# A change to a kernel

A Trainium2 kernel in raw Bass. Each change is traced through the code before it is run; then its result is given, and at the end why.

## The inputs

From the reference program:

~~~python
kernel_name = 'mk_adj_ffn_d2_adj_r2_33fd1d'
~~~

The reference program's inputs, by name, type and shape:

~~~text
x: float32 [128, 64, 128]
adj: float32 [128, 64, 64]
L0_gnn_weight: float32 [128, 128]
L0_gnn_bias: float32 [128]
L0_ffn_ln1_w: float32 [128]
L0_ffn_ln2_w: float32 [128]
L0_ffn_wq: float32 [128, 128]
L0_ffn_wk: float32 [64, 128]
L0_ffn_wv: float32 [64, 128]
L0_ffn_wo: float32 [128, 128]
L0_ffn_router_w: float32 [8, 128]
L0_ffn_w1: float32 [8, 341, 128]
L0_ffn_w2: float32 [8, 128, 341]
L0_ffn_w3: float32 [8, 341, 128]
L1_gnn_weight: float32 [128, 128]
L1_gnn_bias: float32 [128]
L1_ffn_router_w1: float32 [128, 64]
L1_ffn_router_b1: float32 [64]
L1_ffn_router_w2: float32 [64, 6]
L1_ffn_router_b2: float32 [6]
L1_ffn_expert_w1: float32 [6, 128, 128]
L1_ffn_expert_b1: float32 [6, 128]
L1_ffn_expert_w2: float32 [6, 128, 128]
L1_ffn_expert_b2: float32 [6, 128]
L1_ffn_expert_w3: float32 [6, 128, 128]
L1_ffn_expert_b3: float32 [6, 128]
~~~

## The kernel

This version passes the check below. Parts that the changes do not touch are left out, as marked.

~~~python
from contextlib import ExitStack
import numpy as np
import concourse.bass as bass
from concourse import mybir
P = 128
NB, NN, C = 128, 64, 128
TOK = NB * NN
TG = 4
GT = TG * P
NG = TOK // GT
GR = GT // NN
NH, HD = 4, 32
# ... lines 13 to 15 left out
NE1, RH = 6, 64
# ... lines 17 to 22 left out
C_ID, C_COS, C_SIN, C_MASK = 0, 128, 192, 256
# ... lines 24 to 27 left out
def constants():
# ... lines 29 to 34 left out
    c[:, C_COS:C_COS + NN] = np.tile(np.cos(emb).T, (NH, 1))
    c[:, C_SIN:C_SIN + NN] = np.tile((np.sin(emb) * sign).T, (NH, 1))
# ... lines 37 to 48 left out
        self.sem, self.names = sem, names.split()
    def at(self, name, g):
        return g * len(self.names) + (self.names.index(name) + 1)
# ... lines 52 to 55 left out
def exists(g):
    return not isinstance(g, int) or 0 <= g < NG
def build(nc, x, adj_t, gnn0_w, gnn0_b, ln1, ln2, wqkv, wo, router0, w13, w2, gnn1_w, gnn1_b,
# ... lines 59 to 62 left out
    V, S, T, G = nc.vector, nc.scalar, nc.tensor, nc.gpsimd
# ... lines 64 to 67 left out
    def first(g):
        return isinstance(g, int) and g == 0
    with ExitStack() as whole:
# ... lines 71 to 74 left out
        sb, sem = sb_in(whole), sem_in(whole)
        banks = [whole.enter_context(nc.psum_tensor(f"bank{i}", [P, 512], f32)) for i in range(8)]
# ... lines 77 to 93 left out
        with ExitStack() as ctx:
            sb, sem = sb_in(ctx), sem_in(ctx)
            f_all = sb("f_all", [P, NG * TG, C])
            gw, gb, wo_sb = sb("gw", [P, C]), sb("gb", [P, C]), sb("wo_sb", [P, C])
# ... lines 98 to 103 left out
            xn, adjt, tT, hp = (sb(n, [P, TG, C]) for n in ("xn", "adjt", "tT", "hp"))
# ... lines 105 to 119 left out
            lg, top, topi = sb("lg", [P, TG, 8]), sb("top", [P, TG, 8]), sb("topi", [P, TG, 8], u32)
# ... lines 121 to 129 left out
            ld_x, ld_adj, ld_w, ld_big, ld_w2 = (sem(n) for n in ("ld_x", "ld_adj", "ld_w", "ld_big", "ld_w2"))
            zeroed = sem("zeroed")
            dve_w, pool_w = sem("dve_w"), sem("pool_w")
            dve_t, pe_t = sem("dve_t"), sem("pe_t")
            B_DEG, B_GNNT, B_GNN, B_HT, B_V = 7, 1, 4, 5, 5
            B_PQ, B_PQS, B_PK, B_PKS = 3, 7, 2, 1
            B_PRT, B_Y = (2, 3), (0, 1)
            B_YT, B_WO, B_F2T, B_LOGITS, B_RANK = 3, 2, 2, 1, 0
# ... lines 138 to 143 left out
            router = Steps(sem("router"), "lg top dtop topi topf carb oh sel rk ohr slotf ssum slot keep car")
# ... lines 145 to 175 left out
            def pair(g, p):
                return (g // 2 + 1) * 16 if isinstance(g, int) else (g - p) * 8 + 16
            def stream(g, t):
                return base_all[:, bass.ds(g * TG + t, 1), :].rearrange("p o c -> p (o c)")
            with nc.Block() as block:
# ... lines 181 to 269 left out
                                pool.wait_ge(router.sem, router.at("lg", g - 1))
# ... lines 271 to 298 left out
                def _(act):
# ... lines 300 to 349 left out
                    def exp(g):
                        if g is not None:
# ... lines 352 to 354 left out
                            for t in range(TG):
                                for h in range(NH):
                                    last = S.activation(pr[:, t, h, :], sc[:, t, h, :], ACT.Exp, scale=SCALE,
                                                        bias=nmx[:, t * NH + h:t * NH + h + 1])
# ... lines 359 to 417 left out
                def _(dve):
# ... lines 419 to 473 left out
                    def x1_(g):
                        if g is not None:
                            dve.wait_ge(at["gnn"], g + 1)
                            V.tensor_tensor(base_all[:, bass.ds(g * TG, TG), :], banks[B_GNN][:, :].rearrange("p (t c) -> p t c", t=TG),
                                            base_all[:, bass.ds(g * TG, TG), :], ALU.add).then_inc(at["x1"], 1)
# ... lines 479 to 511 left out
                    def rope(g, dst, bank, col, projected, done, used):
                        if g is not None:
# ... lines 514 to 516 left out
                            V.tensor_tensor(dst[:, :].rearrange("p (g t) -> p g t", g=GR),
                                            banks[bank][:, :].rearrange("p (g t) -> p g t", g=GR),
                                            cst[:, col:col + NN].unsqueeze(1).broadcast_to([P, GR, NN]), ALU.mult).then_inc(done, 1)
# ... lines 520 to 564 left out
                    def f2_(g):
                        if g is not None:
# ... lines 567 to 571 left out
                            V.tensor_tensor(f2[:, :, :], banks[B_WO][:, :].rearrange("p (t c) -> p t c", t=TG),
                                            f_all[:, bass.ds(g * TG, TG), :], ALU.add).then_inc(at["f2"], 1)
                    def base(g):
                        if g is not None:
                            dve.wait_ge(at["f2"], g + 1)
                            V.tensor_tensor(base_all[:, bass.ds(g * TG, TG), :], f2[:, :, :], base_all[:, bass.ds(g * TG, TG), :], ALU.add).then_inc(at["base"], 1)
# ... lines 578 to 583 left out
                    def lg_(g):
                        if g is not None:
                            dve.wait_ge(at["rms"], g + 1)
                            dve.wait_ge(at["logits"], g + 1)
                            V.tensor_tensor(lg[:, :, :], banks[B_LOGITS][:, 0:TG * NN].rearrange("p (t e) -> p t e", t=TG)[:, :, 0:8],
                                            rr2[:, :].unsqueeze(2).broadcast_to([P, TG, 8]), ALU.mult).then_inc(router.sem, 1)
                    def top_(g):
                        if g is not None:
                            dve.wait_ge(router.sem, router.at("lg", g))
# ... lines 593 to 607 left out
                    def oh_(g):
                        if g is not None:
                            dve.wait_ge(router.sem, router.at("topf", g))
                            V.tensor_tensor(oh[:, :, :, :], topf[:, :, :].unsqueeze(3).broadcast_to([P, TG, 2, 8]),
                                            iota8.unsqueeze(1).unsqueeze(1).broadcast_to([P, TG, 2, 8]), ALU.is_equal).then_inc(router.sem, 1)
# ... lines 613 to 635 left out
                    def dtop_(g):
                        if g is not None:
# ... lines 638 to 640 left out
                            V.tensor_tensor(dtop[:, :, :], top[:, :, :], top[:, :, 0:1].broadcast_to([P, TG, 8]), ALU.subtract).then_inc(router.sem, 1)
# ... lines 642 to 654 left out
                    def gate(g):
                        if g is not None:
                            dve.wait_ge(at["rec"], g + 1)
                            V.tensor_tensor(gates_all[:, bass.ds(g, 1), :].rearrange("p o (t k) -> p (o t) k", k=2), etop[:, :, 0:2],
                                            rec[:, :].unsqueeze(2).broadcast_to([P, TG, 2]), ALU.mult).then_inc(at["gate"], 1)
                    def rk(g):
                        if g is not None:
                            dve.wait_ge(at["rank"], g + 1)
                            V.tensor_tensor(rank[:, :, :], banks[B_RANK][:, 0:TG * 8].rearrange("p (t e) -> p t e", t=TG),
                                            cst[:, C_BASE:C_BASE + 8].unsqueeze(1).broadcast_to([P, TG, 8]), ALU.add).then_inc(router.sem, 1)
                    def ohr_(g):
                        if g is not None:
                            dve.wait_ge(router.sem, router.at("rk", g))
                            V.tensor_tensor(ohr[:, :, :, :], oh[:, :, :, :], rank[:, :, :].unsqueeze(2).broadcast_to([P, TG, 2, 8]), ALU.mult).then_inc(router.sem, 1)
# ... lines 669 to 672 left out
                    def slot(g, p):
                        if g is not None:
                            dve.wait_ge(router.sem, router.at("slotf", g))
                            if has(g - 2):
                                dve.wait_ge(scattered[p], pair(g, p) * (2 * TG) - 16 * 2 * TG)
                            V.tensor_copy(slot_now0[p][:, :], slotf[:, :]).then_inc(router.sem, 1)
                            V.tensor_copy(slots_f[:, bass.ds(g, 1), :].rearrange("p o s -> p (o s)"), slotf[:, :]).then_inc(router.sem, 1)
# ... lines 680 to 745 left out
                def _(pe):
                    def deg_(g):
                        if g is not None:
                            if first(g):
                                pe.wait_ge(ld_w, 16 * 8)
                            pe.wait_ge(ld_adj, g * 32 + 32)
# ... lines 752 to 756 left out
                    def gnnT(g):
                        if g is not None:
                            pe.wait_ge(ld_adj, g * 32 + 32)
                            pe.wait_ge(at["xn"], g + 1)
# ... lines 761 to 768 left out
                    def gnn(g):
                        if g is not None:
# ... lines 771 to 773 left out
                            pe.wait_ge(at["tT"], g + 1)
# ... lines 775 to 894 left out
                    def logits(g):
                        if g is not None:
                            pe.wait_ge(at["f2Tc"], g + 1)
                            if exists(g + 2):
                                pe.wait_ge(at["tT"], g + 3)
# ... lines 900 to 921 left out
                    def warm7(g):
                        if exists(g - 1):
                            pe.wait_ge(router.sem, router.at("lg", g - 1))
                        elif exists(g + 1):
                            pe.wait_ge(at["tT"], g + 2)
# ... lines 927 to 995 left out
        with ExitStack() as ctx:
# ... lines 997 to 1000 left out
            prodT = sb("prodT", [P, 2, KC * P])
            ld = [sem(f"ld_slots{u}") for u in range(4)]
            st = [sem(f"st_slots{j}") for j in range(2)]
            padded, real = sem("padded"), sem("real_slots")
            pt = [sem(n) for n in ("pe_xT", "pe_h", "pe_prodT", "pe_y")]
            xT_done, h_done, prodT_done, y_done = pt
# ... lines 1007 to 1020 stand in the diff
            deg = [sb(f"deg{i}", [P, TG]) for i in range(2)]
            f3_hi = [sb(f"f3_hi{i}", [P, GT], f32r) for i in range(2)]
            f3_lo = [sb(f"f3_lo{i}", [P, GT], f32r) for i in range(2)]
            gateT = [sb(f"gateT{i}", [40, GT]) for i in range(2)]
            gateS = [sb(f"gateS{i}", [24, GT], f32r) for i in range(2)]
            gate_bc = [sb(f"gate_bc{i}", [P, NE1, GT]) for i in range(2)]
            ew1 = gate_bc[0][:, :, :].rearrange("p n t -> p (n t)")[:, 0:NE1 * C]
            x2a, x2, xn, xb, tT, f3, ob = (sb(n, [P, TG, C]) for n in ("x2a", "x2", "xn_c", "xb_c", "tT_c", "f3", "ob"))
            xscale = sb("xscale", [P, TG])
            upto = x2[:, :, :].rearrange("p t c -> p (t c)").rearrange("p (j e) -> p j e", e=8)
            work = x2a[:, :, :].rearrange("p t c -> p (t c)")
            below, reached, longer8 = work[:, 0:MB], work[:, MB:3 * MB].rearrange("p (n j) -> p n j", n=2), work[:, 192:320].rearrange("p (n a b) -> p n a b", n=2, a=8)
            passed, longer, order8, hit, hit_no = (work[:, 320 + n * 16:336 + n * 16].rearrange("p (n e) -> p n e", n=2) for n in range(5))
            row_no, n_passed, nth, exp_no, real_no, shift = (work[:, 400 + n * 2:402 + n * 2] for n in range(6))
            entry = work[:, 412:416].rearrange("p (r n) -> p r n", r=2)
            tabled, TABLE = sem("tabled"), 20
            tile_aT, tile_tT, tile_gnn = sem("tile_aT"), sem("tile_tT"), sem("tile_gnn")
# ... lines 1038 to 1044 stand in the diff
            rk, ohr, gate = sb("rk", [P, TG, 2]), sb("ohr_c", [P, TG, 2, 8]), sb("gate", [P, TG, C])
            h1 = [sb(f"h1_{i}", [P, GT]) for i in range(3)]
            h2 = [f[:, :, :].rearrange("p t c -> p (t c)") for f in flat] + [act1[:, :, :].rearrange("p u c -> p (u c)")[:, 0:GT]]
            h2g = [w[:, :, :].rearrange("p u c -> p (u c)")[:, 0:GT] for w in (xs, ys, prod)]
            oT = prodT[:, :, :].rearrange("p u c -> p (u c)")[:, 0:GT]
            spare, spare2 = sb("spare_c", [P, 1]), sb("spare_d", [P, 8])
            ld_w, ld_adj = sem("ld_w1"), [sem(f"ld_adj_c{i}") for i in range(2)]
            zeroed, prepared = sem("zeroed1"), sem("prepared")
# ... lines 1053 to 1060 stand in the diff
            FIRST_M, LAST_M = 0, "m5"
            DEEP = 6
            EVEN = DEEP + DEEP % 2
            at = signals(sem, "pick held add0 add1 st0 mv0 var0 rstd0 scale xn xb aT tT gnn x3 "
                              "st1 mv1 var1 rstd1 f3 f3T hi lo rh rhr logits "
                              "etop ep gateT gTc eb oTc oT ob")
            per = {n[0].rstrip("012345"): Steps(sem("per_" + n[0]), " ".join(n)) for n in (
# ... lines 1068 to 1070 left out
                ("rb0", "rb1", "rb2", "rb4", "rb3", "rb5"),
                ("m0", "m1", "m2", "m3", "m4", "m5"),
                ("c0", "c1", "c2", "c3", "c4", "c5"))}
            router = Steps(sem("router"), "lg top dtop z zr pk dp topi e1 topf rk0 oh rk1 ohr gate ghi glo")
            def reused(engine, by, n, g):
                if n >= 3:
                    engine.wait_ge(per[by].sem, per[by].at(f"{by}{n - 3}", g))
                elif has(g - 1):
                    engine.wait_ge(per[by].sem, per[by].at(f"{by}{n + 3}", g - 1))
            def quarter(k, u):
                return (k // 4 + 1) * 16 if isinstance(k, int) else (k - u) * 4 + 16
# ... lines 1082 to 1089 left out
            def filled(g):
                return min(8 * TG * (g + 1), NBLK) if isinstance(g, int) else NBLK
            def later(g, n):
                return None if isinstance(g, int) and g < n else g
            def live(k, back):
                return not isinstance(k, int) or 0 <= k - back < NBLK
# ... lines 1096 to 1110 left out
            def pair(g, p):
                return (g // 2 + 1) * 16 if isinstance(g, int) else (g - p) * 8 + 16
            def stream(g, t):
                return base_all[:, bass.ds(g * TG + t, 1), :].rearrange("p o c -> p (o c)")
            with nc.Block() as block:
                @block.sync
                def _(sp):
                    row_reg = nc.alloc_register(mybir.EngineType.SP, "row")
                    def row_of(k):
                        sp.reg_load(row_reg, table[0:1, 1, bass.ds(k, 1)])
                        return sp.snap(row_reg, min_val=0, max_val=ROWS - P)
                    def block_of(k, u):
                        if live(k, 0):
                            if isinstance(k, int) and k == 0:
                                sp.wait_ge(scattered[0], 16 * TG * NG)
                            if isinstance(k, int) and k < NE0:
                                value = sp.value_load(due[0:1, k:k + 1], min_val=16 * 2 * TG * (NG // 2 - 1), max_val=16 * TG * NG)
                                row = k * REG * P
                            else:
                                if isinstance(k, int) and k == NE0:
# ... lines 1131 to 1137 left out
                            if isinstance(k, int) and k < NE0:
                                sp.wait_ge(scattered[1], value)
                            sp.dma_start(xs[:, u, :], slots_in[bass.ds(row, P), :]).then_inc(ld[u], 16)
                        if live(k, 8) and u % 2 == 1:
                            sp.wait_ge(y_copied, k - 7)
                            sp.dma_start(slots_out[bass.ds((k - 9) * P, 2 * P), :].rearrange("(t p) c -> p t c", p=P),
# ... lines 1144 to 1156 stand in the diff
                            sp.dma_start(gates_dram[p], gateT[p][32:32 + NE1, :]).then_inc(gates_stored, 16)
                    def gld(g, p):
                        if g is not None:
                            if has(g - 2):
                                sp.wait_ge(per["m"].sem, per["m"].at(LAST_M, g - 2))
                            sp.wait_ge(gates_stored, g * 16 + 16)
                            sp.dma_start(gate_bc[p][:, :, :], gates_dram[p].partition_broadcast(P)).then_inc(gates_loaded[p], 16)
                    def store(g):
                        if g is not None:
                            sp.wait_ge(at["ob"], g + 1)
                            sp.dma_start(out[bass.ds(g * GT, GT), :].rearrange("(t p) c -> p t c", p=P), ob[:, :, :]).then_inc(stored, 16)
# ... lines 1168 to 1172 left out
                    def zero_rows(e):
                        row = sp.value_load(fill[0:1, e:e + 1], min_val=0, max_val=ROWS - P)
                        sp.dma_start(slots_in[bass.ds(row, P), :], zrow[:, :]).then_inc(zero_fill, 16)
                    def block_and_adj(k, u):
                        block_of(k, u)
                        if isinstance(k, int) and k in (3, 5):
                            zero_rows(k - 3)
                            zero_rows(k - 2)
                        if isinstance(k, int) and LOOPED < k <= LOOPED + 2:
# ... lines 1182 to 1184 left out
                    sp.wait_ge(stored, 16 * NG)
                @block.gpsimd
                def _(pool):
                    def last_group():
                        G.memset(prod[:, :, HIDP:KC * P], 0.0).then_inc(padded, 1)
                        for n in range(2 * TG):
# ... lines 1191 to 1208 stand in the diff
                        G.tensor_tensor(deg_all[:, :], deg_all[:, :], mhalf[:, :], ALU.pow).then_inc(prepared, 1)
                        pool.wait_ge(ld_w, 16 * NW)
                        for high, w in ((ew1_hi, ew1), (rw1_hi, rw1), (eb3_hi, eb3)):
                            G.tensor_copy(high[:, :], w[:, :]).then_inc(prepared, 1)
                        pool.wait_ge(prepared, 4)
                        for low, w, high in ((ew1_lo, ew1, ew1_hi), (rw1_lo, rw1, rw1_hi), (eb3_s, eb3, eb3_hi)):
                            G.tensor_tensor(low[:, :], w[:, :], high[:, :].bitcast(f32), ALU.subtract).then_inc(prepared, 1)
                        pool.wait_ge(prepared, 7)
                        G.tensor_copy(eb3_s[0:16, :], eb3_hi[0:16, :].bitcast(f32)).then_inc(prepared, 1)
                        pool.wait_ge(prepared, 8)
                    def gt(n, g, p):
                        if g is not None:
                            if n == 0:
                                if isinstance(g, int) and g < 5:
# ... lines 1223 to 1229 left out
                                G.tensor_tensor(spare[:, :], mhalf[:, 0:1], mhalf[:, 0:1], ALU.add).then_inc(at["held"], 1)
                            if isinstance(g, int) and g < 2:
                                pool.wait_ge(y_copied, 40 + 2 * n if g == 0 else 72 + 2 * n if n < 4 else LOOPED + 1 + n)
                            G.indirect_dma_start(out=rows[p][:, n, :], out_offset=None, in_=slots_out[0:filled(g) * P, :],
                                                 in_offset=bass.IndirectOffsetOnAxis(ap=slot_now[p][:, n:n + 1], axis=0),
                                                 bounds_check=filled(g) * P - 1).then_inc(gathered[p], 16)
                    def xb_(g):
                        if g is not None:
# ... lines 1238 to 1240 left out
                            G.tensor_tensor(xb[:, :, :], x2[:, :, :], gb[:, :].unsqueeze(1).broadcast_to([P, TG, C]), ALU.add).then_inc(at["xb"], 1)
                    def rstd0(g):
                        if g is not None:
# ... lines 1244 to 1246 left out
                            G.tensor_tensor(rs_a[:, :], var_a[:, :], mhalf[:, 0:TG], ALU.pow).then_inc(at["rstd0"], 1)
                    def rstd1(g):
                        if g is not None:
# ... lines 1250 to 1252 left out
                            G.tensor_tensor(rs_b[:, :], var_b[:, :], mhalf[:, 0:TG], ALU.pow).then_inc(at["rstd1"], 1)
# ... lines 1254 to 1271 left out
                def _(act):
                    S.preload_act_table(ACT.Silu)
                    for e in range(NE0 // 2, NE0):
                        row = act.value_load(fill[0:1, e:e + 1], min_val=0, max_val=ROWS - P)
                        act.dma_start(slots_in[bass.ds(row, P), :], zrow[:, :]).then_inc(zero_fill2, 16)
                    def block_of(k, u):
                        if live(k, 2):
# ... lines 1279 to 1281 left out
                            S.activation(act1[:, u % 2, :], banks[1 + u % 2][:, 0:HIDP], ACT.Silu).then_inc(silu_done, 1)
                        if live(k, 3):
# ... lines 1284 to 1286 left out
                            S.activation(prodT[:, (u - 3) % 2, :], banks[5 + (u - 3) % 2][:, 0:KC * P], ACT.Copy).then_inc(prodT_copied, 1)
                        if live(k, 0):
# ... lines 1289 to 1291 left out
                            S.activation(xT_hi[:, u % 2, :], banks[0][:, 0:P], ACT.Copy).then_inc(hi_done, 1)
                    def ra(n, g):
                        if g is not None:
                            act.wait_ge(per["a"].sem, per["a"].at(f"a{n}", g))
                            reused(act, "b", n, g)
                            S.activation(h1[n % 3][:, :], banks[B_A[n]][:, :], ACT.Relu, bias=eb1[:, n:n + 1]).then_inc(per["ra"].sem, 1)
                    def rb(n, g):
                        if g is not None:
                            act.wait_ge(per["b"].sem, per["b"].at(f"b{n}", g))
                            reused(act, "m", n, g)
                            S.activation(h2[n % 3][:, :], banks[B_B[n]][:, :], ACT.Relu, bias=eb2[:, n:n + 1]).then_inc(per["rb"].sem, 1)
                    def tT_(g):
                        if g is not None:
# ... lines 1305 to 1311 stand in the diff
                            if has(g - 2):
                                act.wait_ge(per["a"].sem, per["a"].at("a5", g - 2))
                            S.activation(f3_hi[p][:, :], banks[B_F3T][:, :], ACT.Copy).then_inc(at["hi"], 1)
                    def rhr(g):
                        if g is not None:
# ... lines 1317 to 1323 stand in the diff
                            if has(g - 1):
                                act.wait_ge(router.sem, router.at("pk", g - 1))
                            S.activation(etop[:, :, :], dtop[:, :, :], ACT.Exp).then_inc(at["etop"], 1)
                    def ep_(g):
                        if g is not None:
                            act.wait_ge(router.sem, router.at("dp", g))
                            if has(g - 1):
                                act.wait_ge(router.sem, router.at("rk1", g - 1))
                            S.activation(ep[:, :], dp[:, :], ACT.Exp).then_inc(at["ep"], 1)
                    def gTc(g, p):
                        if g is not None:
                            act.wait_ge(at["gateT"], g + 1)
                            if has(g - 2):
                                act.wait_ge(gates_loaded[p], pair(g, p) - 16)
                                act.wait_ge(at["eb"], g - 1)
                            S.activation(gateT[p][32:40, :], banks[B_GATET][32:40, :], ACT.Copy)
                            S.activation(gateS[p][:, :], banks[B_GATET][0:24, :], ACT.Copy).then_inc(at["gTc"], 1)
                    def oTc(g):
                        if g is not None:
# ... lines 1343 to 1345 left out
                            S.activation(oT[:, :], banks[B_C][:, :], ACT.Copy).then_inc(at["oTc"], 1)
                    def body(g, p):
                        tT_(later(g[0], 1))
                        ra(0, g[1])
                        rb(5, g[2])
                        gTc(g[1], p[1])
                        ra(1, g[1])
                        rb(0, g[1])
                        ra(3, g[1])
                        oTc(g[2])
                        rb(1, g[1])
# ... lines 1357 to 1372 left out
                def _(dve):
# ... lines 1374 to 1412 left out
                    def x3_tile(t):
                        if t == 0:
                            dve.wait_ge(at["xb"], 1)
                        if t < TG - 1:
                            dve.wait_ge(tile_gnn, t + 1)
# ... lines 1418 to 1422 left out
                    def block_of(k, u):
                        if live(k, 1):
# ... lines 1425 to 1427 left out
                            if isinstance(k, int) and 0 <= k - AHEAD - 1 < TG:
                                t = k - AHEAD - 1
                                if t < TG - 1:
                                    dve.wait_ge(tile_aT, t + 1)
                                else:
                                    dve.wait_ge(at["aT"], 1)
                                V.tensor_copy(tT[:, t, :], banks[0][:, P:2 * P]).then_inc(tile_tT if t < TG - 1 else at["tT"], 1)
# ... lines 1435 to 1456 left out
                    def real_slots(step):
                        if step == 0:
                            V.tensor_tensor(lt, slots.unsqueeze(2).broadcast_to([P, NS, 8]),
                                            cst[:, C_BASE + 1:C_BASE + 9].unsqueeze(1).broadcast_to([P, NS, 8]), ALU.is_ge).then_inc(real, 1)
# ... lines 1461 to 1472 left out
                        elif step == 4:
                            dve.wait_ge(real, 7)
                            V.tensor_tensor(least, lt, at_row.unsqueeze(2).broadcast_to([P, NS, 8]), ALU.add).then_inc(real, 1)
                        elif step == 5:
                            dve.wait_ge(real, 8)
                            V.tensor_tensor(least, least, nblk[:, :].unsqueeze(1).broadcast_to([P, NS, 8]), ALU.min).then_inc(real, 1)
# ... lines 1479 to 1486 left out
                    def pick(g, p):
                        if g is not None:
                            if has(g - 2):
                                dve.wait_ge(gathered[p], pair(g, p) * (2 * TG) - 16 * 2 * TG)
                            V.tensor_copy(slot_now[p][:, :], slots_all[:, bass.ds(g, 1), :].rearrange("p o s -> p (o s)"))
                            V.tensor_copy(gate_now[p][:, :], gates_all[:, bass.ds(g, 1), :].rearrange("p o s -> p (o s)")).then_inc(at["pick"], 1)
                    def add0(g, p):
                        if g is not None:
                            dve.wait_ge(gathered[p], pair(g, p) * (2 * TG))
# ... lines 1496 to 1526 left out
                    def scale(g, p):
                        if g is not None:
                            dve.wait_ge(at["rstd0"], g + 1)
                            V.tensor_copy(deg[p][:, :], deg_all[:, bass.ds(g * TG, TG)])
                            V.tensor_tensor(xscale[:, :], rs_a[:, :], deg_all[:, bass.ds(g * TG, TG)], ALU.mult).then_inc(at["scale"], 1)
                    def xn_(g):
                        if g is not None:
                            dve.wait_ge(at["scale"], g + 1)
                            if has(g - 1):
                                dve.wait_ge(at["aT"], g)
                            for t in range(TG):
                                last = V.tensor_scalar(xn[:, t, :], x2[:, t, :], mv_a[:, t, 0:1], xscale[:, t:t + 1], ALU.subtract, ALU.mult)
                            last.then_inc(at["xn"], 1)
# ... lines 1540 to 1574 left out
                    def lo(g, p):
                        if g is not None:
                            dve.wait_ge(at["hi"], g + 1)
                            if has(g - 2):
                                dve.wait_ge(per["a"].sem, per["a"].at("a5", g - 2))
                            V.tensor_tensor(f3_lo[p][:, :], banks[B_F3T][:, :], f3_hi[p][:, :].bitcast(f32), ALU.subtract).then_inc(at["lo"], 1)
                    def m(n, g, p):
                        if g is not None:
                            dve.wait_ge(per["rb"].sem, per["rb"].at(f"rb{n}", g))
                            if n == FIRST_M:
                                dve.wait_ge(gates_loaded[p], pair(g, p))
                                if first(g):
                                    for j in range(2):
                                        dve.wait_ge(st[j], NBLK // 4 * 16)
                            reused(dve, "c", n, g)
                            V.tensor_tensor(h2g[n % 3][:, :], h2[n % 3][:, :], gate_bc[p][:, n, :], ALU.mult).then_inc(per["m"].sem, 1)
# ... lines 1591 to 1598 stand in the diff
                            held(3)
                            for t in range(TG):
                                last = V.max(top[:, t, :], lg[:, t, :])
                            last.then_inc(router.sem, 1)
                    def topi_(g):
                        if g is not None:
                            dve.wait_ge(router.sem, router.at("top", g))
                            held(4)
                            for t in range(TG):
                                last = V.max_index(topi[:, t, :], top[:, t, :], lg[:, t, :])
# ... lines 1609 to 1613 left out
                    def oh_(g):
                        if g is not None:
                            dve.wait_ge(router.sem, router.at("topf", g))
                            V.tensor_tensor(oh[:, :, :, :], topf[:, :, :].unsqueeze(3).broadcast_to([P, TG, 2, 8]),
                                            iota8.unsqueeze(1).unsqueeze(1).broadcast_to([P, TG, 2, 8]), ALU.is_equal).then_inc(router.sem, 1)
                    def dtop_(g):
                        if g is not None:
# ... lines 1621 to 1623 left out
                            V.tensor_tensor(dtop[:, :, :], top[:, :, :], top[:, :, 0:1].broadcast_to([P, TG, 8]), ALU.subtract).then_inc(router.sem, 1)
# ... lines 1625 to 1632 left out
                    def pk_(g):
                        if g is not None:
                            dve.wait_ge(router.sem, router.at("zr", g))
                            V.tensor_tensor(pk[:, :, :], etop[:, :, 0:2], zr[:, :].unsqueeze(2).broadcast_to([P, TG, 2]), ALU.mult).then_inc(router.sem, 1)
# ... lines 1637 to 1654 left out
                    def ohr_(g):
                        if g is not None:
                            dve.wait_ge(router.sem, router.at("rk1", g))
                            V.tensor_tensor(ohr[:, :, :, :], oh[:, :, :, :], rk[:, :, :].unsqueeze(3).broadcast_to([P, TG, 2, 8]), ALU.mult).then_inc(router.sem, 1)
# ... lines 1659 to 1664 left out
                    def ghi_(g):
                        if g is not None:
                            dve.wait_ge(router.sem, router.at("gate", g))
                            V.tensor_copy(gate[:, :, 0:32].bitcast(f32r).rearrange("p t (k e) -> p t k e", e=8)[:, :, 0:4:2, :],
                                          gate[:, :, 32:40].unsqueeze(2).broadcast_to([P, TG, 2, 8])).then_inc(router.sem, 1)
# ... lines 1670 to 1758 left out
                    def block_and_ahead(k, u):
                        block_of(k, u)
                        if isinstance(k, int):
# ... lines 1762 to 1764 left out
                    sweep(dve, body)
                @block.tensor
                def _(pe):
                    experts = [nc.alloc_register(mybir.EngineType.PE, f"expert{u}") for u in range(4)]
                    def expert(u):
                        return pe.snap(experts[u], min_val=0, max_val=NE0 - 1)
# ... lines 1771 to 1784 stand in the diff
                        if live(k, 4):
                            e = expert(u)
                            pe.wait_ge(prodT_copied, k - 3)
                            if live_prior(k, 5):
                                pe.wait_ge(y_copied, k - 4)
                            if isinstance(k, int) and k == 5:
                                pe.wait_ge(tabled, TABLE)
# ... lines 1792 to 1794 left out
                            for n in range(KC):
                                last = T.matmul(banks[7][:, 0:C], prodT[:, u % 2, n * P:(n + 1) * P],
                                                w2_sb[:, bass.ds(e * (KC * C) + n * C, C)], start=n == 0, stop=n == KC - 1)
                            last.then_inc(y_done, 1)
                        if live(k, 0):
                            pe.wait_ge(ld[u], quarter(k, u))
                            if live_prior(k, 1):
                                pe.wait_ge(lo_done, k)
# ... lines 1803 to 1808 stand in the diff
                            if live_prior(k, 3):
                                pe.wait_ge(prod_done, k - 2)
                            for n in range(2):
                                for q, (xx, ww) in enumerate(((xT_hi, w13_hi), (xT_hi, w13_lo), (xT_lo, w13_hi))):
                                    last = T.matmul(banks[1 + 2 * n + par][:, 0:HIDP], xx[:, par, :],
                                                    ww[:, bass.ds(e * (2 * HIDP) + n * HIDP, HIDP)], start=q == 0, stop=q == 2)
                            last.then_inc(h_done, 1)
# ... lines 1816 to 1822 left out
                        if live(k, 0):
                            if isinstance(k, int) and k == NE0:
                                pe.wait_ge(tabled, TABLE + 2)
                            pe.reg_load(experts[u], table[0:1, 0, bass.ds(k, 1)])
                    def fill_up(n):
                        for k in range(n):
# ... lines 1829 to 1840 stand in the diff
                            pe.wait_ge(at["tT"], g + 1)
                            if exists(g - 2):
                                pe.wait_ge(per["rb"].sem, per["rb"].at("rb3", g - 2))
                            elif exists(g - 1):
                                pe.wait_ge(at["x3"], g)
                            for t in range(TG):
                                last = T.matmul(banks[B_GNN][:, t * P:(t + 1) * P], tT[:, t, :], gw[:, :], start=True, stop=True)
                            last.then_inc(at["gnn"], 1)
                    def f3T(g):
                        if g is not None:
                            pe.wait_ge(at["f3"], g + 1)
                            if exists(g - 1):
                                pe.wait_ge(per["rb"].sem, per["rb"].at("rb0", g - 1))
                            for t in range(TG):
                                last = T.transpose(banks[B_F3T][:, t * P:(t + 1) * P], f3[:, t, :], ident)
                            last.then_inc(at["f3T"], 1)
                    def rh(g, p):
                        if g is not None:
# ... lines 1859 to 1865 stand in the diff
                            pe.wait_ge(at["rhr"], g + 1)
# ... lines 1867 to 1873 stand in the diff
                            pe.wait_ge(router.sem, router.at("glo", g))
                            if exists(g - 1):
                                pe.wait_ge(per["rb"].sem, per["rb"].at("rb4", g - 1))
                            for t in range(TG):
                                last = T.transpose(banks[B_GATET][:, t * P:(t + 1) * P], gate[:, t, :], ident)
                            last.then_inc(at["gateT"], 1)
                    def a(n, g, p):
                        if g is not None:
                            if FIRST_F3 == f"a{n}":
                                pe.wait_ge(at["lo"], g + 1)
                            if n == 0:
                                pe.wait_ge(per["ra"].sem, per["ra"].at("ra2", g))
                            elif n == 1:
                                pe.wait_ge(router.sem, router.at("lg", g))
                            elif n == 3:
                                if exists(g - 1):
                                    pe.wait_ge(per["rb"].sem, per["rb"].at("rb5", g - 1))
                                elif exists(g - 2):
                                    pe.wait_ge(at["ob"], g - 1)
                            elif n == 4:
                                if exists(g - 1):
                                    pe.wait_ge(per["ra"].sem, per["ra"].at("ra4", g - 1))
                            elif n == 5:
                                pe.wait_ge(per["ra"].sem, per["ra"].at("ra1", g))
                            w = slice(n * C, (n + 1) * C)
                            for q, (ww, ff) in enumerate(((ew1_hi, f3_hi), (ew1_hi, f3_lo), (ew1_lo, f3_hi))):
                                last = T.matmul(banks[B_A[n]][:, :], ww[:, w], ff[p][:, :], start=q == 0, stop=q == 2)
                            last.then_inc(per["a"].sem, 1)
                    def b(n, g):
                        if g is not None:
                            pe.wait_ge(per["ra"].sem, per["ra"].at(f"ra{n}", g))
# ... lines 1905 to 1909 left out
                            elif n == 3:
                                if exists(g + 1):
                                    pe.wait_ge(at["x3"], g + 2)
                                elif exists(g - 1):
                                    pe.wait_ge(per["rb"].sem, per["rb"].at("rb3", g - 1))
                            elif n == 4:
                                pe.wait_ge(per["rb"].sem, per["rb"].at("rb1", g))
                            elif n == 5:
                                if exists(g - 1):
                                    pe.wait_ge(at["ob"], g)
                                else:
                                    pe.wait_ge(per["ra"].sem, per["ra"].at("ra3", g))
                            T.matmul(banks[B_B[n]][:, :], ew2[:, n * C:(n + 1) * C], h1[n % 3][:, :], start=True, stop=True).then_inc(per["b"].sem, 1)
                    def c(n, g):
                        if g is not None:
                            pe.wait_ge(per["m"].sem, per["m"].at(f"m{n}", g))
                            if n == 0:
                                pe.wait_ge(per["rb"].sem, per["rb"].at("rb2", g))
                            T.matmul(banks[B_C][:, :], ew3[:, n * C:(n + 1) * C], h2g[n % 3][:, :], start=n == 0, stop=False).then_inc(per["c"].sem, 1)
# ... lines 1929 to 1932 left out
                    def oT_(g):
                        if g is not None:
                            pe.wait_ge(at["oTc"], g + 1)
                            if exists(g + 1):
                                pe.wait_ge(per["ra"].sem, per["ra"].at("ra3", g + 1))
# ... lines 1938 to 1975 left out
def laid_out(inp):
    a = {k: np.ascontiguousarray(v) for k, v in inp.items()}
    half = HD // 2
# ... lines 1979 to 1990 left out
    return dict(
        x=a["x"].reshape(TOK, C),
        adj_t=a["adj"].transpose(0, 2, 1).reshape(TOK, NN),
# ... lines 1994 to 1998 left out
        gnn1_w=a["L1_gnn_weight"], gnn1_b=a["L1_gnn_bias"],
        r1_w1=a["L1_ffn_router_w1"], r1_b1=a["L1_ffn_router_b1"].reshape(RH, 1),
        r1_w2=r2, r1_b2=a["L1_ffn_router_b2"],
# ... lines 2002 to 2016 left out
~~~

## The check

Each version is built for the chip and then run in the instruction-level simulator with its race detector on. The run must end, and the outputs must be finite and agree with the reference within bounds. A version can fail by a data race, a semaphore race, a deadlock, NaN or inf, wrong values, a read of memory that it has not written, or a refusal by the build. The simulator fills memory that was never written with NaN and refuses most reads of bytes that still belong to an earlier tile.

## Change 1, to the kernel above

~~~diff
--- before.py
+++ after.py
@@ -1007,14 +1007,14 @@
             hi_done, silu_done, prodT_copied = sem("hi_done"), sem("silu_done"), sem("prodT_copied")
             lo_done, prod_done, y_copied = sem("lo_done"), sem("prod_done"), sem("y_copied")
             gw, gb = sb("gw1", [P, C]), sb("gb1", [P, C])
-            rw1, rw1_hi, rw1_lo = sb("rw1", [P, RH]), sb("rw1_hi", [P, RH], f32r), sb("rw1_lo", [P, RH], f32r)
-            rb1, rw2, rb2 = sb("rb1", [RH, 1]), sb("rw2", [RH, 8]), sb("rb2", [P, 8])
+            rw1, rw1_hi, rw1_lo = sb("rw1", [P, P]), sb("rw1_hi", [P, P], f32r), sb("rw1_lo", [P, P], f32r)
+            rb1, rw2, rb2 = sb("rb1", [P, 1]), sb("rw2", [P, 8]), sb("rb2", [P, 8])
             ew1_hi, ew1_lo = sb("ew1_hi", [P, NE1 * C], f32r), sb("ew1_lo", [P, NE1 * C], f32r)
             ew2, ew3 = sb("ew2", [P, NE1 * C]), sb("ew3", [P, NE1 * C])
             eb1, eb2 = sb("eb1", [P, NE1]), sb("eb2", [P, NE1])
             eb3, eb3_hi, eb3_s = sb("eb3", [24, C]), sb("eb3_hi", [24, C], f32r), sb("eb3_s", [24, C], f32r)
             mhalf = sb("mhalf1", [P, NG * TG])
-            adjt = [sb(f"adjt_c{i}", [P, TG, C]) for i in range(2)]
+            adjt = [sb(f"adjt_c{i}", [P, TG, NN]) for i in range(2)]
             rows = [sb(f"expert_rows{i}", [P, 2 * TG, C]) for i in range(2)]
             slot_now = [sb(f"slot_c{i}", [P, 2 * TG], u32) for i in range(2)]
             gate_now = [sb(f"gate_c{i}", [P, 2 * TG]) for i in range(2)]
@@ -1038,7 +1038,7 @@
             AHEAD = LOOPED + 8
             st_a, mv_a, var_a, rs_a = sb("st_c", [P, TG, 6]), sb("mv_c", [P, TG, 2]), sb("var_c", [P, TG]), sb("rs_c", [P, TG])
             st_b, mv_b, var_b, rs_b = sb("st_d", [P, TG, 6]), sb("mv_d", [P, TG, 2]), sb("var_d", [P, TG]), sb("rs_d", [P, TG])
-            rhT = sb("rhT", [RH, GT])
+            rhT = sb("rhT", [P, GT])
             lg, top, topi = sb("lg_c", [P, TG, 8]), sb("top_c", [P, TG, 8]), sb("topi_c", [P, TG, 8], u32)
             topf, oh, dtop, etop = sb("topf_c", [P, TG, 2]), sb("oh_c", [P, TG, 2, 8]), sb("dtop_c", [P, TG, 8]), sb("etop_c", [P, TG, 8])
             z, zr, pk, dp, ep, e1 = sb("z_c", [P, TG]), sb("zr", [P, TG]), sb("pk", [P, TG, 2]), sb("dp", [P, TG]), sb("ep", [P, TG]), sb("e1", [P, TG])
@@ -1053,8 +1053,8 @@
             gathered = [sem(f"gathered{i}") for i in range(2)]
             gates_loaded = [sem(f"gates_loaded{i}") for i in range(2)]
             gates_stored, stored = sem("gates_stored"), sem("stored")
-            NW = 14
-            B_AT, B_GNN, B_F3T, B_RH, B_LOGITS, B_GATET = 2, 6, 5, 2, 7, 0
+            NW = 17
+            B_AT, B_GNN, B_F3T, B_RH, B_LOGITS, B_GATET = (2, 0), 6, 5, 2, (7, 2), 0
             B_A, B_B = (5, 7, 5, 3, 4, 7), (5, 0, 1, 6, 0, 3)
             B_C, B_OT = 1, 3
             FIRST_F3 = "rh"
@@ -1144,13 +1144,9 @@
                                          ys[:, u - 1:u + 1, :]).then_inc(st[u // 2], 16)
                     def lda(g, p):
                         if g is not None:
-                            if first(g):
-                                sp.wait_ge(zeroed, 2)
                             if has(g - 2):
                                 sp.wait_ge(at["aT"], g - 1)
-                            src = adj_t[bass.ds(g * GT, GT), :].rearrange("(t b m) n -> b m t n", b=2, m=NN)
-                            for k in range(2):
-                                sp.dma_start(adjt[p][k * NN:(k + 1) * NN, :, k * NN:(k + 1) * NN], src[k]).then_inc(ld_adj[p], 16)
+                            sp.dma_start(adjt[p][:, :, :], adj_t[bass.ds(g * GT, GT), :].rearrange("(t p) n -> p t n", p=P)).then_inc(ld_adj[p], 16)
                     def gst(g, p):
                         if g is not None:
                             sp.wait_ge(at["gTc"], g + 1)
@@ -1191,18 +1187,16 @@
                             G.indirect_dma_start(
                                 out=slots_in, out_offset=bass.IndirectOffsetOnAxis(ap=slot_now0[1][:, n:n + 1], axis=0),
                                 in_=flat[1][:, n // 2, :], in_offset=None, bounds_check=ROWS - 1).then_inc(scattered[1], 16)
-                            if n in (1, 3):
-                                G.memset(adjt[n // 2][:, :, :], 0.0).then_inc(zeroed, 1)
-                            elif n == 5:
+                            if n == 5:
                                 G.memset(gate[:, :, :], 0.0).then_inc(zeroed, 1)
                     def weights():
                         G.memset(mhalf[:, :], -0.5).then_inc(padded, 1)
                         G.memset(rb2[:, :], -1e30).then_inc(zeroed, 1)
                         G.memset(eb3[:, :], 0.0).then_inc(zeroed, 1)
                         pool.wait_ge(padded, 2)
-                        pool.wait_ge(zeroed, 5)
-                        for dst, src in ((gw[:, :], gnn1_w), (gb[:, :], gnn1_b.partition_broadcast(P)), (rw1[:, :], r1_w1),
-                                         (rb1[:, :], r1_b1), (rw2[:, :], r1_w2), (rb2[:, 0:NE1], r1_b2.partition_broadcast(P)),
+                        pool.wait_ge(zeroed, 3)
+                        for dst, src in ((gw[:, :], gnn1_w), (gb[:, :], gnn1_b.partition_broadcast(P)), (rw1[:, 0:RH], r1_w1), (rw1[:, RH:P], r1_w1),
+                                         (rb1[0:RH, :], r1_b1), (rb1[RH:P, :], r1_b1), (rw2[0:RH, :], r1_w2), (rw2[RH:P, :], r1_w2), (rb2[:, 0:NE1], r1_b2.partition_broadcast(P)),
                                          (ew1[:, :], e_w1), (ew2[:, :], e_w2), (ew3[:, :], e_w3), (eb1[:, :], e_b1), (eb2[:, :], e_b2),
                                          (eb3[0:NE1, :], e_b3), (eb3[8:8 + NE1, :], e_b3), (eb3[16:16 + NE1, :], e_b3)):
                             pool.dma_start(dst, src).then_inc(ld_w, 16)
@@ -1305,7 +1299,9 @@
                             act.wait_ge(at["aT"], g + 1)
                             if has(g - 1):
                                 act.wait_ge(at["gnn"], g)
-                            S.activation(tT[:, :, :], banks[B_AT][:, :], ACT.Copy).then_inc(at["tT"], 1)
+                            for b in range(2):
+                                last = S.activation(tT[:, :, b * NN:(b + 1) * NN], banks[B_AT[b]][:, 0:TG * NN].rearrange("p (t n) -> p t n", t=TG), ACT.Copy)
+                            last.then_inc(at["tT"], 1)
                     def hi(g, p):
                         if g is not None:
                             act.wait_ge(at["f3T"], g + 1)
@@ -1317,7 +1313,7 @@
                             act.wait_ge(at["rh"], g + 1)
                             if has(g - 1):
                                 act.wait_ge(at["logits"], g)
-                            S.activation(rhT[:, :], banks[B_RH][0:RH, :], ACT.Relu, bias=rb1[:, :]).then_inc(at["rhr"], 1)
+                            S.activation(rhT[:, :], banks[B_RH][:, :], ACT.Relu, bias=rb1[:, :]).then_inc(at["rhr"], 1)
                     def etop_(g):
                         if g is not None:
                             act.wait_ge(router.sem, router.at("dtop", g))
@@ -1591,8 +1587,10 @@
                     def lg_(g):
                         if g is not None:
                             dve.wait_ge(at["logits"], g + 1)
-                            V.tensor_tensor(lg[:, :, :], banks[B_LOGITS][:, 0:TG * 8].rearrange("p (t e) -> p t e", t=TG),
-                                            rb2[:, :].unsqueeze(1).broadcast_to([P, TG, 8]), ALU.add).then_inc(router.sem, 1)
+                            for j in range(2):
+                                last = V.tensor_tensor(lg[:, j:TG:2, :], banks[B_LOGITS[j]][:, 0:TG * 4].rearrange("p (t e) -> p t e", t=TG // 2),
+                                                       rb2[:, :].unsqueeze(1).broadcast_to([P, TG // 2, 8]), ALU.add)
+                            last.then_inc(router.sem, 1)
                     def top_(g):
                         if g is not None:
                             dve.wait_ge(router.sem, router.at("lg", g))
@@ -1771,14 +1769,14 @@
                     def first_group(t):
                         if t == 0:
                             pe.wait_ge(prepared, 8)
-                            pe.wait_ge(ld_adj[0], 32)
+                            pe.wait_ge(ld_adj[0], 16)
                             pe.wait_ge(at["xn"], 1)
                         if 1 <= t < TG:
                             pe.wait_ge(tile_tT, t)
                         elif t == TG:
                             pe.wait_ge(at["tT"], 1)
                         if 0 <= t < TG:
-                            T.matmul(banks[0][:, P:2 * P], xn[:, t, :], adjt[0][:, t, :], start=True, stop=True).then_inc(tile_aT if t < TG - 1 else at["aT"], 1)
+                            T.matmul(banks[0][:, P:P + NN], xn[0:NN, t, :], adjt[0][0:NN, t, :], start=True, stop=True)
                         if 1 <= t <= TG:
                             T.matmul(banks[0][:, 2 * P:3 * P], tT[:, t - 1, :], gw[:, :], start=True, stop=True).then_inc(tile_gnn if t < TG else at["gnn"], 1)
                     def block_of(k, u):
@@ -1803,6 +1801,9 @@
                             if isinstance(k, int):
                                 first_group(k - AHEAD)
                             T.transpose(banks[0][:, 0:P], xs[:, u, :], ident).then_inc(xT_done, 1)
+                            if isinstance(k, int) and 0 <= k - AHEAD < TG:
+                                t = k - AHEAD
+                                T.matmul(banks[0][:, P + NN:2 * P], xn[NN:P, t, :], adjt[0][NN:P, t, :], start=True, stop=True).then_inc(tile_aT if t < TG - 1 else at["aT"], 1)
                         if live(k, 1):
                             e, par = expert((u - 1) % 4), (u - 1) % 2
                             pe.wait_ge(lo_done, k)
@@ -1829,12 +1830,16 @@
                             T.matmul(banks[3][:, 0:2 * P], ident, cst[:, 0:2 * P], start=True, stop=True)
                     def aT(g, p):
                         if g is not None:
-                            pe.wait_ge(ld_adj[p], pair(g, p) * 2)
+                            pe.wait_ge(ld_adj[p], pair(g, p))
                             pe.wait_ge(at["xn"], g + 1)
                             if exists(g - 1):
-                                pe.wait_ge(at["rhr"], g)
-                            for t in range(TG):
-                                last = T.matmul(banks[B_AT][:, t * P:(t + 1) * P], xn[:, t, :], adjt[p][:, t, :], start=True, stop=True)
+                                pe.wait_ge(router.sem, router.at("lg", g - 1))
+                            if exists(g - 2):
+                                pe.wait_ge(per["rb"].sem, per["rb"].at("rb4", g - 2))
+                            for t in range(TG):
+                                for b in range(2):
+                                    last = T.matmul(banks[B_AT[b]][:, t * NN:(t + 1) * NN], xn[b * NN:(b + 1) * NN, t, :],
+                                                    adjt[p][b * NN:(b + 1) * NN, t, :], start=True, stop=True)
                             last.then_inc(at["aT"], 1)
                     def gnn(g):
                         if g is not None:
@@ -1859,7 +1864,7 @@
                             if FIRST_F3 == "rh":
                                 pe.wait_ge(at["lo"], g + 1)
                             for q, (ww, ff) in enumerate(((rw1_hi, f3_hi), (rw1_hi, f3_lo), (rw1_lo, f3_hi))):
-                                last = T.matmul(banks[B_RH][0:RH, :], ww[:, :], ff[p][:, :], start=q == 0, stop=q == 2)
+                                last = T.matmul(banks[B_RH][:, :], ww[:, :], ff[p][:, :], start=q == 0, stop=q == 2)
                             last.then_inc(at["rh"], 1)
                     def logits(g):
                         if g is not None:
@@ -1867,7 +1872,8 @@
                             if exists(g - 1):
                                 pe.wait_ge(per["ra"].sem, per["ra"].at("ra5", g - 1))
                             for t in range(TG):
-                                last = T.matmul(banks[B_LOGITS][:, t * 8:t * 8 + 8], rhT[:, t * P:(t + 1) * P], rw2[:, :], start=True, stop=True)
+                                half = slice(t % 2 * RH, (t % 2 + 1) * RH)
+                                last = T.matmul(banks[B_LOGITS[t % 2]][:, t // 2 * 8:t // 2 * 8 + 8], rhT[half, t * P:(t + 1) * P], rw2[half, :], start=True, stop=True)
                             last.then_inc(at["logits"], 1)
                     def gateT_(g):
                         if g is not None:
~~~

### Trace

1. The diff, hunk by hunk.
- 1007: `rw1*` grow to [128,128], `rb1`, `rw2` to 128 partitions; `adjt` shrinks to [128,4,64].
- 1038: `rhT` becomes [128,512].
- 1053: `NW` 14 to 17; `B_AT` = (2,0); `B_LOGITS` = (7,2).
- 1144: `lda` drops its `zeroed` wait; one DMA per group on `ld_adj[p]`.
- 1191: two `adjt` memsets go; `zeroed` wait 5 to 3; `rw1`, `rb1`, `rw2` loaded twice.
- 1305: `tT_` copies from banks 2 and 0.
- 1317: `rhr` reads all 128 partitions of bank 2.
- 1591: `lg_` reads banks 7 and 2.
- 1771: `first_group` waits `ld_adj[0]` 16; its matmul takes rows 0:64, no increment.
- 1803: a matmul on rows 64:128 into bank 0 follows the transpose and carries the increment.
- 1829: `aT` has new waits and eight K=64 matmuls into banks 2 and 0.
- 1859: `rh` writes 128 partitions.
- 1867: `logits` alternates row halves and banks 7, 2.

2. Counts. The load list now has gw, gb, rw1×2, rb1×2, rw2×2, rb2 (9), ew1, ew2, ew3, eb1, eb2 (14), eb3×3 (17): `NW = 17` agrees. `zeroed` gets gate, rb2, eb3: 3, as waited. `ld_adj[p]` rises 16 per group; `pair(g, p)` gives 16 for g = 0, 1, 32 for g = 2, and 128 for g = 15, the eighth load on p = 1. Other waits on `zeroed` could sit in left-out lines; none is printed.

3. Does `lda` lose protection with the `zeroed` wait? That wait ordered the load after the memsets, which are gone. The new DMA fills all of `adjt[p]`, so no byte is read unwritten. The wait also placed the load after GpSimd's earlier work; where `lda(0)` is called is left out (lines 1182 to 1184), behind `block_of`.

4. Values. Row r of the group is t·128 + b·64 + m, so partition b·64+m holds what the old block diagonal held. Output column b·64+n of the old product summed only rows of block b. The new matmul into `banks[B_AT[b]][:, t*64:(t+1)*64]` is that sum, and `tT_` places it at `tT[:, t, b*64:...]`. `rw1` doubled gives `rhT` two equal halves, with `rb1` doubled too. Logits: t=0 bank 7 columns 0:8, t=1 bank 2 0:8, t=2 bank 7 8:16, t=3 bank 2 8:16. `lg[:, j:TG:2, :]` reads columns 0:16 of bank j's entry as t = j, j+2. Both operands of each K=64 matmul start on the same partition, 0 or 64. The arithmetic is preserved, and SBUF shrinks about 2 KiB in `adjt` while growing under 1 KiB.

5. Bank 2 in the loop. Order per group: aT(g), tT(g), gnn, x3, f3, f3T, lo, rh(g), rhr(g), logits(g), lg(g). `rh(g)` waits `at["lo"]`, downstream of `tT(g)`; `logits` waits `at["rhr"], g + 1`, the reader of bank 2; `aT(g+1)` waits `router.at("lg", g)`, incremented on the last VectorE read. Bank 2 is ordered throughout, and `lg` implies the dropped `rhr` wait.

6. Bank 0 in the loop. Its users are now aT, gateT, b1 and b4. `aT(g)` waits `rb4(g-2)`. `gateT_(g-1)` waits `glo(g-1)`, which follows `lg(g-1)`, so whether `aT(g)` precedes it depends on the TensorE body, which is left out (1938 to 1975). If aT(g) comes first, gateT(g-1) must follow `tT_(g)`, ScalarE's read of bank 0. The printed waits of `gateT_` are `glo(g-1)` and `rb4(g-2)`. In the ScalarE body, `tT_(g[0])` comes first, then `ra(0, g[1])`, `rb(5, g[2])`, `gTc(g[1])`. With the `rb` order rb0 rb1 rb2 rb4 rb3 rb5, `rb4(g-2)` belongs to the previous body, ahead of `tT_(g)`, so it says nothing of `tT_(g)`. The `glo` chain passes through `etop_` and `ep_` on ScalarE, whose places in the body are left out. No wait on `at["tT"]` was added to `gateT_`; under the old code none was needed, since `tT_` read bank 2 alone.

7. Can the `glo` chain cover it? `gTc(g[1])` is fourth in the body and needs gateT(g-1), hence `glo(g-1)`, hence `etop_(g-1)` and `ep_(g-1)`. None of the three calls before `gTc` is one of these, so they ran in the previous body, before `tT_(g)`. The VectorE part of the chain shows no printed wait on `at["tT"]` except through `x3`-type steps downstream of `gnn(g)`, whose place is left out. TensorE's own earlier waits could cover it: `gnn(g)` waits `at["tT"], g + 1`, and would order gateT if issued before it. That order is in the left-out body. The other order, gateT(g-1) before aT(g), would let aT overwrite bank 0 ahead of `gTc(g-1)`, which sits after `tT_(g)` on ScalarE; no wait covers that. The step stays open: possible race, not shown certain.

8. Deadlock from the new waits? `lg(g-1)` precedes `a(1, g-1)` by a printed wait, and `gTc(g-1)` depends on it; `rb4(g-2)` precedes `tT_(g)` on ScalarE by step 6. `lg(g-1)` needs `logits(g-1)`, which waits `ra5(g-2)` and `rhr(g-1)`, both from the previous ScalarE body as `etop_(g-1)` is. No cycle appears in the printed lines.

9. The first group, which runs earlier than any loop body. For t = 0 (k = AHEAD), TensorE issues: matmul rows 0:64 into `banks[0][:, 128:192]`; the transpose into `banks[0][:, 0:128]`; then matmul rows 64:128 into `banks[0][:, 192:256]`. For t = 1 to 3 the `gnn` matmul into columns 256:384 also lies between. Both half matmuls have M = 128 and write all four quadrants of bank 0, from row tiles (0,0) and (64,0). No wait stands between them: only `T.transpose`, whose `xT_done` increment TensorE does not wait on.

10. Does the transpose close it? The Trainium skill, PSUM — Partial Sum Buffer, states that different row tiles cannot access one bank at once, that software must synchronise them, and that two such writes of one tiling mode into one bank × quadrant raise a collision. It also states that matmuls start and complete in program order, yet tiled matmuls overlap under that same order. The transpose uses all 128 rows and so shares rows with each half; whether that counts as the required synchronisation, the Trainium skill does not say. No semaphore links the first half to the second. In `aT` and `logits` the two halves go to different banks, and each bank sees one row tile; this place alone shares a bank.

11. The moved increment. VectorE's `tensor_copy(tT[:, t, :], banks[0][:, P:2 * P])` waits `tile_aT` t+1, or `at["aT"]` for the last t, now raised by the second half, the last writer. The next t's first half waits `tile_tT, t`. Each `start=True` clears only written-bits, and nothing accumulates in bank 0 here. That pairing holds.

12. Weighing. Shapes, counts and values check out. Two race candidates remain: step 9's two row tiles writing bank 0 with no semaphore between them, printed in full and met first; and step 7's gateT write against `tT_` on bank 0, with no added wait. Against both stands an unseen TensorE order and a full-array instruction between the halves. Either candidate fails the same way, so the forecast is a data race on bank 0.

Verdict before the run: it fails with a data race (chance of passing: 42 in 100).

### Result

The version failed with a data race.

~~~text
PsumBankConflict: PSUM bank conflict (core 0): PE WRITE(bank0) and the earlier PE WRITE(bank0) both use PSUM bank 0, partitions 0-31, and nothing orders them: the earlier instruction is PE instruction #3682 and engine PE is only synchronized with PE instructions through #3669. PSUM collision: two Tensor Engine matmuls from different row tiles (stationary operands at SBUF partitions 0 and 64, tiling mode 64x128) write the same PSUM bank quadrant (partitions 0-127 and 0-127) without ordering. The PE array runs different row tiles of one tiling mode concurrently; on trn2 this is NRT error 1004 (PSUM_COLLISION) at 4 or more fp32 columns per matmul and silently wrong sums at 1-2 columns.
Prior Instruction I-8280 :  PE Matmult wait:S[xn]>=1 out=[dt.float32@bank0_set+128:[[512, 128], [1, 64]]] in=[dt.float32@adjt_c0_set:[[256, 64], [1, 64]], dt.float32@xn_c_set:[[512, 64], [1, 128]]] start_tensor_calc=True stop_tensor_calc=True tile_size=(64, 128) tile_position=(0, 0) 
Current Instruction I-8282 :  PE Matmult out=[dt.float32@bank0_set+192:[[512, 128], [1, 64]]] in=[dt.float32@adjt_c0_set+16384:[[256, 64], [1, 64]], dt.float32@xn_c_set+32768:[[512, 64], [1, 128]]] start_tensor_calc=True stop_tensor_calc=True tile_size=(64, 128) tile_position=(64, 0)  update:S[tile_aT]++1
~~~

## Trying a fix

Step 9 found it: I-8280 at tile position (0, 0) and I-8282 at (64, 0) write bank 0 with no wait between. A wait before a first-placed second half also spares ScalarE's post-`xT_done` read. Step 7's likely unordered `gateT_` write needs `at["tT"]`.

~~~diff
--- before.py
+++ after.py
@@ -1036,4 +1036,5 @@
             tabled, TABLE = sem("tabled"), 20
             tile_aT, tile_tT, tile_gnn = sem("tile_aT"), sem("tile_tT"), sem("tile_gnn")
+            tile_half = sem("tile_half")
             AHEAD = LOOPED + 8
             st_a, mv_a, var_a, rs_a = sb("st_c", [P, TG, 6]), sb("mv_c", [P, TG, 2]), sb("var_c", [P, TG]), sb("rs_c", [P, TG])
@@ -1777,5 +1778,7 @@
                             pe.wait_ge(at["tT"], 1)
                         if 0 <= t < TG:
-                            T.matmul(banks[0][:, P:P + NN], xn[0:NN, t, :], adjt[0][0:NN, t, :], start=True, stop=True)
+                            T.matmul(banks[0][:, P:P + NN], xn[0:NN, t, :], adjt[0][0:NN, t, :], start=True, stop=True).then_inc(tile_half, 1)
+                            pe.wait_ge(tile_half, t + 1)
+                            T.matmul(banks[0][:, P + NN:2 * P], xn[NN:P, t, :], adjt[0][NN:P, t, :], start=True, stop=True).then_inc(tile_aT if t < TG - 1 else at["aT"], 1)
                         if 1 <= t <= TG:
                             T.matmul(banks[0][:, 2 * P:3 * P], tT[:, t - 1, :], gw[:, :], start=True, stop=True).then_inc(tile_gnn if t < TG else at["gnn"], 1)
@@ -1802,7 +1805,4 @@
                                 first_group(k - AHEAD)
                             T.transpose(banks[0][:, 0:P], xs[:, u, :], ident).then_inc(xT_done, 1)
-                            if isinstance(k, int) and 0 <= k - AHEAD < TG:
-                                t = k - AHEAD
-                                T.matmul(banks[0][:, P + NN:2 * P], xn[NN:P, t, :], adjt[0][NN:P, t, :], start=True, stop=True).then_inc(tile_aT if t < TG - 1 else at["aT"], 1)
                         if live(k, 1):
                             e, par = expert((u - 1) % 4), (u - 1) % 2
@@ -1879,4 +1879,6 @@
                         if g is not None:
                             pe.wait_ge(router.sem, router.at("glo", g))
+                            if exists(g + 1):
+                                pe.wait_ge(at["tT"], g + 2)
                             if exists(g - 1):
                                 pe.wait_ge(per["rb"].sem, per["rb"].at("rb4", g - 1))
~~~

The first half raises `tile_half` to t + 1 and the second half waits for it, so the row tiles are ordered. The transpose again comes last, as before the change, so `xT_done` releases no reader under a write of the halves. The new wait in `gateT_` would deadlock if TensorE issued aT(g+1) after gateT(g), but ScalarE's order speaks against that. One more semaphore is needed. A fault in left-out lines could still show; passing is the likelier outcome. Chance of passing: 77 in 100.

The patched version passed the check.

The run confirms that the halves are now ordered and that the added waits do not deadlock; nothing was run on a chip. `tile_half` cures the reported fault. The patch also moves the second half ahead of the transpose; the semaphore without that move was not tested. The `at["tT"]` wait in `gateT_` was a guess at left-out lines, was not tested alone, and may be more order than needed. The remark on ScalarE's read also leans on a left-out wait: only the activation on `banks[0][:, 0:P]` is printed.

## Why change 1 failed

The deciding rule stands in the message and in the Trainium skill, PSUM — Partial Sum Buffer: different row tiles must not write one bank quadrant at the same time, and software has to order them. Before the change no such order was needed, since a single matmul on all 128 rows wrote these columns. At 64 columns an overlap gives error 1004 on the chip; whether the transpose between the halves prevents it there was not run.

The trace in hindsight. Steps 9 and 10 decided it, naming the pair, columns and row tiles. The result settles step 10's doubt for the checker: the transpose is not ordering.

Step 4's sizes hold: `adjt` shrinks 2 × 1024 bytes per partition, while `rw1`, `rw1_hi` and `rw1_lo` gain 3 × 256 = 768 bytes. Step 10 is false in "each bank sees one row tile": bank 2 takes row tile (0, 0) from `aT` and row tile (64, 0) from `logits`, though the waits traced in step 5 order those two. Step 12's count of two race candidates leaves one out: the second half was issued after the transpose, so if ScalarE's read of `banks[0][:, 0:P]` waits only for `xT_done`, nothing printed keeps that read apart from the second half's write to the same bank. ScalarE's wait is in left-out lines, and the failing run stopped before it could show this.

Steps 6 to 8 rested on left-out engine bodies. The failing run stopped at the first fault, and the patched version adds a wait to `gateT_`, so neither run shows whether step 7's race existed.

To carry over. When a matmul is split by rows, as here into halves starting at partitions 0 and 64, check every place, special first-group code included, where matmuls from different row tiles write the same quadrant of one PSUM bank. Such writes of one tiling mode need separate banks or quadrants, or waits, direct or through other engines, or an explicit drain, that start the second only after the first has completed; a transpose issued in between, as here, does not satisfy the checker.
